# Double-buffering the routed row staging tile, with the pair pipeline unrolled by two on every engine that shares `slots`

A Trainium2 kernel in raw Bass, reviewed for correctness before it was run.

## The reference

~~~python
import numpy as np
import jax
import jax.numpy as jnp
def _softmax(x, axis=-1):
    return jax.nn.softmax(x, axis=axis)
def _gelu(x):
    return jax.nn.gelu(x, approximate=True)
def _silu(x):
    return jax.nn.silu(x)
def _sigmoid(x):
    return jax.nn.sigmoid(x)
def _layernorm(x, axis=-1, eps=1e-05):
    m = jnp.mean(x, axis=axis, keepdims=True)
    v = jnp.var(x, axis=axis, keepdims=True)
    return (x - m) / jnp.sqrt(v + eps)
def _scatter_add(tgt, idx, src, axis=0):
    return tgt.at[idx].add(src)
def _segment_sum(src, seg, n):
    return jax.ops.segment_sum(src, seg, n)
kernel_name = 'mk_flamingo_gated_d1_seqx_r4_c4e83a'
def setup_inputs(seed: int=0):
    np.random.seed(seed)
    _w = jnp.asarray
    def _rec_inputs():
        import jax
        import jax.numpy as jnp
        _rk = jax.random.key(seed)
        x = 7.22e-05 + 1 * jax.random.normal(jax.random.fold_in(_rk, 1), (8, 512, 256), jnp.float32)
        _lenS = 512 - jax.random.randint(jax.random.fold_in(_rk, 7), (8,), 0, max(1, 512 // 4) + 1, jnp.int32)
        _lenS2 = 512 - jax.random.randint(jax.random.fold_in(_rk, 8), (8,), 0, max(1, 512 // 4) + 1, jnp.int32)
        _ctx_1024P = jax.random.normal(jax.random.fold_in(_rk, 11), (8, 16, 256), jnp.float32)
        _ctx_1024c = jax.random.dirichlet(jax.random.fold_in(_rk, 511), 0.3 * jnp.ones((16,), jnp.float32), (8, 512))
        _ctx_1024t = jnp.einsum('bsk,bkd->bsd', _ctx_1024c, _ctx_1024P)
        _ctx_1024t = _ctx_1024t * jax.lax.rsqrt(jnp.mean(jnp.square(_ctx_1024t)) + 1e-12) * 0.953939
        ctx_1024 = 4.13588e-05 + 0.999923 * (_ctx_1024t + 0.3 * jax.random.normal(jax.random.fold_in(_rk, 611), (8, 512, 256), jnp.float32))
        _g = jax.random.normal(jax.random.fold_in(_rk, 9001), (2, 1), jnp.float32)
        _g = jnp.sign(_g) * jnp.maximum(jnp.abs(_g), 1.0) + (_g == 0) * 1.0
        g_xattn = _g[0]
        g_ffn = _g[1]
        return (x, ctx_1024, g_xattn, g_ffn)
    x, ctx_1024, g_xattn, g_ffn = _rec_inputs()
    def _L0_xattn_setup():
        import jax, jax.numpy as jnp
        import numpy as np
        D_EMB = 256
        N_HEADS = 16
        D_K = D_EMB // N_HEADS
        B, L = (4, 512)
        key = jax.random.key(seed)
        kx, kc, kq, kk, kv, ko = jax.random.split(key, 6)
        bound = float(np.sqrt(3.0 / D_EMB))
        uni = lambda k: jax.random.uniform(k, (D_EMB, D_EMB), jnp.float32, -bound, bound)
        return {'x': jax.random.normal(kx, (B, L, D_EMB), jnp.float32), 'context': jax.random.normal(kc, (B, L, D_EMB), jnp.float32), 'Wq': uni(kq), 'Wk': uni(kk), 'Wv': uni(kv), 'Wo': uni(ko)}
    _L0_xattn_all = _L0_xattn_setup()
    _L0_xattn_in = {k: v for k, v in _L0_xattn_all.items() if k in ('Wq', 'Wk', 'Wv', 'Wo')}
    del _L0_xattn_all
    def _L0_ffn_setup():
        import jax, jax.numpy as jnp
        import numpy as np
        H = 256
        I = 256
        E = 8
        key = jax.random.key(seed)
        ks = jax.random.split(key, 8)
        s = 0.02
        x = jax.random.normal(ks[0], (4, 512, H), dtype=jnp.float32)
        Wg = jax.random.normal(ks[1], (H, E), dtype=jnp.float32) * s
        bg = jnp.zeros((E,), dtype=jnp.float32)
        W1 = jax.random.normal(ks[2], (E, H, I), dtype=jnp.float32) * s
        b1 = jnp.zeros((E, I), dtype=jnp.float32)
        W2 = jax.random.normal(ks[3], (E, I, H), dtype=jnp.float32) * s
        b2 = jnp.zeros((E, H), dtype=jnp.float32)
        return {'x': x, 'Wg': Wg, 'bg': bg, 'W1': W1, 'b1': b1, 'W2': W2, 'b2': b2}
    _L0_ffn_all = _L0_ffn_setup()
    _L0_ffn_in = {k: v for k, v in _L0_ffn_all.items() if k in ('Wg', 'bg', 'W1', 'b1', 'W2', 'b2')}
    del _L0_ffn_all
    return {'x': x, 'ctx_1024': ctx_1024, 'g_xattn': g_xattn, 'g_ffn': g_ffn, 'L0_xattn_Wq': _L0_xattn_in['Wq'], 'L0_xattn_Wk': _L0_xattn_in['Wk'], 'L0_xattn_Wv': _L0_xattn_in['Wv'], 'L0_xattn_Wo': _L0_xattn_in['Wo'], 'L0_ffn_Wg': _L0_ffn_in['Wg'], 'L0_ffn_bg': _L0_ffn_in['bg'], 'L0_ffn_W1': _L0_ffn_in['W1'], 'L0_ffn_b1': _L0_ffn_in['b1'], 'L0_ffn_W2': _L0_ffn_in['W2'], 'L0_ffn_b2': _L0_ffn_in['b2']}
def reference(x, ctx_1024, g_xattn, g_ffn, L0_xattn_Wq, L0_xattn_Wk, L0_xattn_Wv, L0_xattn_Wo, L0_ffn_Wg, L0_ffn_bg, L0_ffn_W1, L0_ffn_b1, L0_ffn_W2, L0_ffn_b2):
    import jax
    import jax.numpy as jnp
    def _L0_xattn_ref(x, context, Wq, Wk, Wv, Wo):
        import jax, jax.numpy as jnp
        import numpy as np
        D_EMB = 256
        N_HEADS = 16
        D_K = D_EMB // N_HEADS
        B, L = (4, 512)
        b, length, d = x.shape
        Q = (x @ Wq.T).reshape(b, length, N_HEADS, D_K).swapaxes(-2, -1)
        K = (context @ Wk.T).reshape(b, length, N_HEADS, D_K).swapaxes(-2, -1)
        V = (context @ Wv.T).reshape(b, length, N_HEADS, D_K).swapaxes(-2, -1)
        qk = jnp.einsum('blih,bljh->blij', Q, K) / jnp.sqrt(jnp.asarray(D_K, x.dtype))
        attn = jax.nn.softmax(qk, axis=-1)
        valued = jnp.einsum('blij,bljh->blih', attn, V)
        concat = valued.swapaxes(-2, -1).reshape(b, length, d)
        return concat @ Wo.T
    def _L0_ffn_ref(x, Wg, bg, W1, b1, W2, b2):
        import jax, jax.numpy as jnp
        import numpy as np
        H = 256
        I = 256
        E = 8
        B, S, Hd = x.shape
        xf = x.reshape(-1, Hd)
        logits = xf @ Wg + bg
        gates = jax.nn.softmax(logits, axis=-1)
        idx = jnp.argmax(gates, axis=-1)
        h = jax.nn.gelu(jnp.einsum('th,ehi->tei', xf, W1) + b1, approximate=False)
        y = jnp.einsum('tei,eih->teh', h, W2) + b2
        out = jnp.take_along_axis(y, idx[:, None, None], axis=1)[:, 0, :]
        return out.reshape(B, S, Hd)
    x = x + jnp.tanh(g_xattn[0]) * _L0_xattn_ref(_layernorm(x, axis=-1), ctx_1024, L0_xattn_Wq, L0_xattn_Wk, L0_xattn_Wv, L0_xattn_Wo)
    x = x + jnp.tanh(g_ffn[0]) * _L0_ffn_ref(_layernorm(x, axis=-1), L0_ffn_Wg, L0_ffn_bg, L0_ffn_W1, L0_ffn_b1, L0_ffn_W2, L0_ffn_b2)
    return x
_drawn_inputs = setup_inputs
def setup_inputs(seed=0):
    import zlib
    import numpy as np
    out = dict(_drawn_inputs(seed))
    spreads = {'L0_ffn_bg': (0.0, 0.1), 'L0_ffn_b1': (0.0, 0.493), 'L0_ffn_b2': (0.0, 0.1)}
    factors = {}
    for name, (base, spread) in spreads.items():
        noise = np.random.default_rng([zlib.crc32(name.encode()), seed]).standard_normal(out[name].shape)
        drawn = base * np.exp(spread * noise) if base else spread * noise
        out[name] = jnp.asarray(drawn.astype(out[name].dtype))
    for name, factor in factors.items():
        out[name] = (out[name] * factor).astype(out[name].dtype)
    return out
~~~

## The kernel before

This version passed the check below.

Parts that the change does not touch are left out, as marked.

~~~python
from contextlib import ExitStack
import concourse.bass as bass
from concourse import mybir
ALU = mybir.AluOpType
ACT = mybir.ActivationFunctionType
AX = mybir.AxisListType
F32 = mybir.dt.float32
BF16 = mybir.dt.bfloat16
I32 = mybir.dt.int32
U32 = mybir.dt.uint32
P = 128
D = 256
KC = D // P
H = 16
EPS = 1e-5
GB = 4
T8 = 8
T_DVE = 2
E = 8
DE = D + E
RING = 8
ROW = D + 4
C_ID, C_TRI, C_MASK, C_REV, C_BASE, C_TRI8 = 0, P, 2 * P, 2 * P + 8, 2 * P + 16, 2 * P + 24
C_TOK = C_TRI8 + 64
C_NUM = C_TOK + 32
C_BLK = C_NUM + E * 32
C_END = C_BLK + 4
def wait(eng, sem, value):
    if isinstance(value, int) and value <= 0:
        return
    eng.wait_ge(sem, value)
def wait_apart(eng, sem, value, passed):
    if isinstance(value, int) and value <= 0:
        return
    eng.wait_ge(sem, value)
    eng.sem_inc(passed, 1)
class Steps:
    def __init__(self, eng, sem, call, per_call):
        self.eng, self.sem, self.base, self.per, self.at = eng, sem, call * per_call, per_call, 0
    def then(self, ins, passed=None):
        ins.then_inc(self.sem, 1)
        self.at += 1
        assert self.at <= self.per
        if passed is None:
            self.eng.wait_ge(self.sem, self.base + self.at)
        else:
            wait_apart(self.eng, self.sem, self.base + self.at, passed)
def flamingo_block(nc, x, x_t, ctx_t, g_x, g_f, w_kv, w_qg, w_o, wo_t, bg, w1b, w2, b2, consts, out):
    tokens = x.shape[0]
    tiles = tokens // P
    pairs = tiles // 2
    region = P + tokens
    blocks = tiles + E - 1
    x_v = x.rearrange("(p j) d -> p j d", p=P)
    rows = nc.dram_tensor("routed_rows", (E * region, ROW), F32).ap()
    with ExitStack() as stack:
        def sb(name, shape, dt=F32):
            return stack.enter_context(nc.sbuf_tensor("sb_" + name, shape, dt))
        def ps(name, shape):
            return stack.enter_context(nc.psum_tensor("ps_" + name, shape, F32))
        def sem(name):
            return stack.enter_context(nc.semaphore(name))
# ... lines 63 to 70 left out
        w2_sb = sb("w2", [P, E, KC, D])
        b2_sb = sb("b2", [P, E, D])
        gates = sb("gates", [P, 2])
        tg = sb("tg", [P, 2])
        tri = sb("tri", [P, P], BF16)
        ones = sb("ones", [P, P], BF16)
        neg_half = sb("neg_half", [P, 2])
        x_sb = sb("x", [P, tiles, D])
        ct = sb("ct", [P, KC, 2, P])
        st = sb("st", [P, 2, 6])
        mv = sb("mv", [P, 2, 2])
        ve = sb("ve", [P, 2])
        rstd = sb("rstd", [P, 2])
        xt = sb("xt", [P, KC, 2, P])
        q_n = sb("q_n", [P, 2, D])
        xg = sb("xg", [P, pairs, 2, E])
        y_q = sb("y_q", [P, 32, H])
        y_k = sb("y_k", [P, 32, H])
        y_v = sb("y_v", [P, 32, H])
        qt = sb("qt", [P, 32, H])
        kt = sb("kt", [P, 32, H])
        vt = sb("vt", [P, 32, H])
        kb = sb("kb", [P, 32, T8, H])
        vb = sb("vb", [P, 32, T8, H])
        mx = sb("mx", [P, 2, 32])
        pe_x = sb("pe_x", [P, 2, 512])
        sm = sb("sm", [P, 2, 32])
        rs = sb("rs", [P, 2, 32])
        rt = sb("rt", [P, 2, 32])
        at = sb("at", [P, 2, GB, 4, H])
        om = sb("om", [P, 2, H, 32])
        cn = sb("cn", [P, 2, H, H])
        ot = sb("ot", [P, KC, 2, P])
        xs = sb("xs", [P, 2, ROW])
        st1 = sb("st1", [P, 2, 6])
        ve1 = sb("ve1", [P, 2])
        lg = sb("lg", [P, 2, E])
        lm = sb("lm", [P, 2])
        le = sb("le", [P, 2, E])
        lw = sb("lw", [P, 2])
        oh = sb("oh", [P, 2, E])
        oh_b = sb("oh_b", [P, 2, E], BF16)
        base = sb("base", [P, E])
        rb = sb("rb", [P, 2, E])
        tot = sb("tot", [P, 2, E])
        pos = sb("pos", [P, 2])
        pos_i = sb("pos_i", [P, 2], U32)
        pad_row = sb("pad_row", [P, ROW])
        nbm = sb("nbm", [P, E, 32])
        nb = sb("nb", [P, E])
        cmm = sb("cmm", [P, E, E])
        cum = sb("cum", [P, 2, E])
        org = sb("org", [P, E])
        fin = sb("fin", [P, E])
        past = sb("past", [P, 2, E])
        mine = sb("mine", [P, 2, E])
        at_row = sb("at_row", [P, 2, E])
        slack = sb("slack", [P, E])
        lap = sb("lap", [P, 2])
        lap_d = sb("lap_d", [P, 2, 32], BF16)
        skip = sb("skip", [P, 64])
        tab_f = sb("tab_f", [P, 2, 2, 32])
        tab_t = sb("tab_t", [P, 2, 64])
        tab = sb("tab", [P, 2, 64], I32)
        w1_sb = [sb(f"w1_{i}", [P, KC * D + KC]) for i in range(RING)]
        xb = [sb(f"xb_{i}", [P, ROW]) for i in range(RING)]
        xbn = [sb(f"xbn_{i}", [P, D]) for i in range(2)]
        xbt = [sb(f"xbt_{i}", [P, KC, P]) for i in range(2)]
# ... lines 139 to 151 left out
        tanh_ok, mean_done, wqg_ok = sem("tanh_ok"), sem("mean_done"), sem("wqg_ok")
        wog_done, wog_ok = sem("wog_done"), sem("wog_ok")
        passed_dve, passed_pool = sem("passed_dve"), sem("passed_pool")
        ln_step, ln_var, ln_pow, qn_done = sem("ln_step"), sem("ln_var"), sem("ln_pow"), sem("qn_done")
        q_done, k_done, v_done = sem("q_done"), sem("k_done"), sem("v_done")
        yq_out, yk_out, yv_out = sem("yq_out"), sem("yk_out"), sem("yv_out")
        qt_done, kt_done, vt_done = sem("qt_done"), sem("kt_done"), sem("vt_done")
        qt_out, kt_out, vt_out = sem("qt_out"), sem("kt_out"), sem("vt_out")
        kb_done, vb_done = sem("kb_done"), sem("vb_done")
        score_done = sem("score_done")
        max_done, sub_done, exp_done = sem("max_done"), sem("sub_done"), sem("exp_done")
        at_done, at_out = sem("at_done"), sem("at_out")
        sum_done, inv_done, rt_done = sem("sum_done"), sem("inv_done"), sem("rt_done")
        av_done = sem("av_done")
        om_done = sem("om_done")
        cn_done, ot_done, ot_out, wo_done = sem("cn_done"), sem("ot_done"), sem("ot_out"), sem("wo_done")
        res_step, res_var, res_pow = sem("res_step"), sem("res_var"), sem("res_pow")
        pick_step, oh_done, rank_done = sem("pick_step"), sem("oh_done"), sem("rank_done")
        pos_step, rank_read, pos_done = sem("pos_step"), sem("rank_read"), sem("pos_done")
        routed = sem("routed")
        pad_in = sem("pad_in")
        tab_step, tab_done = sem("tab_step"), sem("tab_done")
        lap_done, lap_spread = sem("lap_done"), sem("lap_spread")
        xb_in = [sem(f"xb_in{i}") for i in range(RING)]
        w1_in = [sem(f"w1_in{i}") for i in range(RING)]
        xbn_done, xbt_done, xbt_out = sem("xbn_done"), sem("xbt_done"), sem("xbt_out")
        h_done, gelu_done = sem("h_done"), sem("gelu_done")
        y_done, yb_done, yf_done = sem("y_done"), sem("yb_done"), sem("yf_done")
        stored = [sem(f"stored{i}") for i in range(2)]
        ident = cst[:, C_ID:C_ID + P]
        block = stack.enter_context(nc.Block())
        def slots(eng, pre, slot):
            pre()
            slot(0)
            slot(1)
            with eng.Fori(2, pairs - 1) as k:
                slot(k)
            slot(pairs - 1)
            slot(pairs)
            slot(pairs + 1)
        def has(k, shift):
            return not isinstance(k, int) or 0 <= k + shift < pairs
        def block_slots(eng, slot, skew):
            for b in range(RING):
                slot(b, b, 0)
            with eng.Fori(1, blocks // RING) as turn:
                for q in range(RING):
                    slot(RING * turn + q, q, turn)
            for b in range(blocks - blocks % RING, blocks + skew):
                slot(b, b % RING, b // RING)
        def fetch_w1(eng, b, q):
            ex = eng.value_load(tab[0:1, 1, bass.ds(b, 1)], min_val=0, max_val=E - 1)
            wait(eng, gelu_done, b - RING + 1)
            eng.dma_start(w1_sb[q][:], w1b[bass.ds(ex, 1)].rearrange("a p f -> p (a f)")).then_inc(w1_in[q], 16)
        @block.sync
        def _(sp):
            def load_x(n):
                sp.wait_ge(x_in, 16 * n)
                sp.dma_start(x_sb[:, bass.ds(2 * n, 2), :], x_v[:, bass.ds(2 * n, 2), :]).then_inc(x_in, 16)
            def load(n):
                if has(n, 1):
                    load_x(n + 1)
                sp.wait_ge(v_done, n)
                sp.dma_start(ct[:].rearrange("p a b c -> p (a b c)"),
                             ctx_t[bass.ds(n, 1)].rearrange("a p f -> p (a f)")).then_inc(ct_in, 16)
                sp.wait_ge(q_done, n)
                sp.dma_start(xt[:].rearrange("p a b c -> p (a b c)"),
                             x_t[bass.ds(n, 1)].rearrange("a p f -> p (a f)")).then_inc(xt_in, 16)
            sp.dma_start(ct[:].rearrange("p a b c -> p (a b c)"), ctx_t[0]).then_inc(ct_in, 16)
            sp.dma_start(wkv[:, 0], w_kv[:, 0]).then_inc(wk_in, 16)
            sp.dma_start(wkv[:, 1], w_kv[:, 1]).then_inc(wv_in, 16)
            sp.dma_start(wqg[:], w_qg).then_inc(wq_in, 16)
            sp.dma_start(cst[:], consts).then_inc(cst_in, 16)
# ... lines 225 to 235 left out
            sp.dma_start(rows.rearrange("(e r) w -> r e w", e=E)[0:P],
                         pad_row[:].unsqueeze(1).broadcast_to([P, E, ROW])).then_inc(pad_in, 16)
            sp.dma_start(w2_sb[:], w2).then_inc(late_in, 16)
            sp.dma_start(b2_sb[:].rearrange("p e d -> p (e d)"), b2.partition_broadcast(P)).then_inc(late_in, 16)
            with sp.Fori(3, pairs - 1) as n:
                load(n)
            load(pairs - 1)
            sp.wait_ge(tab_done, 1)
            sp.wait_ge(routed, 32 * pairs)
            sp.wait_ge(pad_in, 16)
            def fetch(b, q, turn):
                row = sp.value_load(tab[0:1, 0, bass.ds(b, 1)], min_val=0, max_val=(E - 1) * region + tokens)
                wait(sp, yf_done, b - RING + 1)
# ... lines 249 to 255 left out
        def _(pe):
# ... lines 257 to 323 left out
                        last = pe.transpose(tr[s][:, g * P:(g + 1) * P],
                                            pe_x[:, s, g * P:(g + 1) * P], ident)
                    last.then_inc(at_done, 1)
            def values(n, s):
                pe.wait_ge(vb_done, n + 1)
                pe.wait_ge(at_out, 2 * n + s + 1)
                for g in range(GB):
                    for c in range(4):
                        i = (g * 4 + c) * 2 + s
                        q = s * 512 + g * P
                        last = pe.matmul(so[32 * c:32 * c + H, q:q + P], lhsT=at[:, s, g, c, :],
                                         rhs=vb[:, i, :, :].rearrange("p t h -> p (t h)"),
                                         start=True, stop=True)
                last.then_inc(av_done, 1)
            def transpose_o(n):
                pe.wait_ge(cn_done, n + 1)
                for kc in range(KC):
                    for s in range(2):
                        q = (kc * 2 + s) * P
                        last = pe.transpose(tr[1][:, q:q + P],
                                            cn[:, s, 8 * kc:8 * kc + 8, :].rearrange("p h i -> p (h i)"), ident)
                last.then_inc(ot_done, 1)
            def project_o(n, more):
                pe.wait_ge(ot_out, n + 1)
                if more:
                    pe.wait_ge(yv_out, n + 3)
                    pe.wait_ge(yk_out, n + 3)
                project(ot, wog, pr, DE, wo_done)
            def ranks(n):
                pe.wait_ge(oh_done, n + 1)
                rhs = oh_b[:].rearrange("p s e -> p (s e)")
                pe.matmul(rank_ps[:, 0:2 * E], lhsT=tri[:], rhs=rhs, start=True, stop=True)
                pe.matmul(rank_ps[:, 2 * E:4 * E], lhsT=ones[:], rhs=rhs, start=True, stop=True).then_inc(rank_done, 1)
            def slot(k):
                more = has(k, 1)
                first = isinstance(k, int) and k == 0
                if isinstance(k, int) and k == 1:
                    pe.wait_ge(consts_ok, 1)
                if more and not first:
                    project_k(k + 1)
                if has(k, 0):
                    scores(k)
                if has(k, -1):
                    transpose_o(k - 1)
                if has(k, -2):
                    ranks(k - 2)
                if isinstance(k, int) and k == 0:
                    pe.wait_ge(wog_ok, 1)
                if more:
                    project_v(k + 1)
                    transpose_k(k + 1)
                    project_q(k + 1)
                    transpose_v(k + 1)
                if has(k, -1):
                    project_o(k - 1, more)
                if has(k, 0):
                    transpose_a(k, more)
                if more:
                    transpose_q(k + 1)
                if has(k, 0):
                    values(k, 0)
                    values(k, 1)
            def pre():
                pe.wait_ge(wk_in, 16)
                project_k(0)
                pe.wait_ge(wq_in, 16)
                pe.wait_ge(zero_ok, 1)
# ... lines 391 to 407 left out
                transpose_q(0)
            slots(pe, pre, slot)
            def transpose_b(b, i):
                pe.wait_ge(xbn_done, b + 1)
# ... lines 412 to 414 left out
                last.then_inc(xbt_done, 1)
            def layer1(b, q, turn):
                i = q % 2
                pe.wait_ge(xbt_out, b + 1)
                pe.wait_ge(w1_in[q], 16 * (turn + 1))
                wait(pe, gelu_done, b - 1)
                for ic in range(KC):
# ... lines 422 to 441 left out
            transpose_b(1, 1)
            def expert_slot(b, q, turn):
                i = q % 2
                known = isinstance(b, int)
                if not known or b < blocks:
                    layer1(b, q, turn)
                if not known or b > 0:
                    layer2(b - 1, 1 - i)
# ... lines 450 to 453 left out
        def _(act):
# ... lines 455 to 467 left out
                wait(act, kb_done, 2 * n)
                act.copy(kt[:].rearrange("p a b -> p (a b)"), tr[0][:]).then_inc(kt_out, 1)
            def copy_vt(n):
                act.wait_ge(vt_done, n + 1)
                wait(act, vb_done, n)
                act.copy(vt[:].rearrange("p a b -> p (a b)"), tr[1][:]).then_inc(vt_out, 1)
            def spread(dst, src, first, end):
                for t in range(first, end):
                    last = act.activation(dst[:, :, t, :], src[:], ACT.Copy, scale=cst[:, C_MASK + t:C_MASK + t + 1])
                return last
            def spread_k(n, first, end):
                if first == T_DVE:
                    wait(act, score_done, 2 * n)
                    act.wait_ge(kt_out, n + 1)
                last = spread(kb, kt, first, end)
                if end == T8:
                    last.then_inc(kb_done, 1)
            def spread_v(n):
                wait(act, av_done, 2 * n)
                act.wait_ge(vt_out, n + 1)
                spread(vb, vt, 0, T8).then_inc(vb_done, 1)
            def exps(n, s):
                act.wait_ge(sub_done, 2 * n + s + 1)
                act.activation(pe_x[:, s, :], pe_x[:, s, :], ACT.Exp, scale=float(H) ** -0.5).then_inc(exp_done, 1)
            def copy_at(n, s):
                act.wait_ge(at_done, 2 * n + s + 1)
                wait(act, av_done, 2 * n)
                act.copy(at[:, s].rearrange("p g c i -> p (g c) i"),
                         tr[s][:].rearrange("p (q w) -> p q w", w=32)[:, :, 0:H]).then_inc(at_out, 1)
            def copy_ot(n):
                act.wait_ge(ot_done, n + 1)
                wait(act, wo_done, n)
                act.copy(ot[:].rearrange("p a b c -> p (a b c)"), tr[1][:]).then_inc(ot_out, 1)
            def slot(k):
                more = has(k, 1)
                if has(k, 0):
                    spread_v(k)
                    exps(k, 0)
                if has(k, -1):
                    copy_ot(k - 1)
                if has(k, 0):
                    exps(k, 1)
                if more:
                    copy_kt(k + 1)
                    spread_k(k + 1, T_DVE, 4)
                    scale_q(k + 1)
                    copy_vt(k + 1)
                    spread_k(k + 1, 4, 5)
                if has(k, 0):
                    copy_at(k, 0)
                    copy_at(k, 1)
                if more:
                    spread_k(k + 1, 5, 6)
                    copy_qt(k + 1)
                    spread_k(k + 1, 6, T8)
            def pre():
                copy_kt(0)
                spread_k(0, T_DVE, 5)
                scale_q(0)
                spread_k(0, 5, T8)
                copy_vt(0)
                copy_qt(0)
                act.wait_ge(gate_in, 48)
                act.activation(tg[:], gates[:], ACT.Tanh).then_inc(tanh_ok, 1)
            slots(act, pre, slot)
            def expert_slot(b, q, turn):
                i = q % 2
                known = isinstance(b, int)
# ... lines 536 to 557 left out
        def _(dve):
# ... lines 559 to 587 left out
                dve.transpose(y_q[:].rearrange("p t h -> p h t"),
                              q_n[:].rearrange("p s (h i) -> p h s i", h=H)).then_inc(yq_out, 1)
            def spread_k(n):
                dve.wait_ge(kt_out, n + 1)
                wait(dve, score_done, 2 * n)
                for t in range(T_DVE):
                    last = dve.tensor_scalar(kb[:, :, t, :], kt[:], cst[:, C_MASK + t:C_MASK + t + 1], None, ALU.mult)
                last.then_inc(kb_done, 1)
            def scores_of(s):
                return so[:, 512 * s:512 * (s + 1)].rearrange("p (t j) -> p t j", j=H)
            def largest(n, s):
                dve.wait_ge(score_done, 2 * n + s + 1)
                dve.tensor_reduce(mx[:, s, :], scores_of(s), AX.X, ALU.max).then_inc(max_done, 1)
            def shift(n, s):
                wait(dve, at_done, 2 * n)
                dve.wait_ge(max_done, 2 * n + s + 1)
                dve.tensor_tensor(pe_x[:, s, :].rearrange("p (t j) -> p t j", j=H), scores_of(s),
                                  mx[:, s, :].unsqueeze(2).broadcast_to([P, 32, H]), ALU.subtract).then_inc(sub_done, 1)
            def sums(n, s):
                dve.wait_ge(exp_done, 2 * n + s + 1)
                dve.tensor_reduce(sm[:, s, :], pe_x[:, s, :].rearrange("p (t j) -> p t j", j=H), AX.X, ALU.add).then_inc(sum_done, 1)
            def invert(n):
                dve.wait_ge(sum_done, 2 * n + 2)
                wait(dve, rt_done, n)
                dve.reciprocal(rs[:], sm[:]).then_inc(inv_done, 1)
            def turn_inverse(n):
                dve.wait_ge(inv_done, n + 1)
                wait(dve, cn_done, n)
                dve.transpose(rt[:].rearrange("p s t -> p (s t)"), rs[:].rearrange("p s t -> p (s t)")).then_inc(rt_done, 1)
            def turn_o(n, s):
                wait(dve, cn_done, n)
                dve.wait_ge(av_done, 2 * n + s + 1)
                dve.transpose(om[:, s], so[:, 512 * s:512 * (s + 1)].rearrange("p (t h) -> p h t", h=H)).then_inc(om_done, 1)
            def residual(n):
                step = Steps(dve, res_step, n, 3)
                dve.wait_ge(wo_done, n + 1)
                wait(dve, routed, 32 * n)
                pr_s = pr[:].rearrange("p (s c) -> p s c", s=2)
                dve.scalar_tensor_tensor(xs[:, :, 0:D], pr_s[:, :, 0:D], tg[:, 0:1],
                                         x_sb[:, bass.ds(2 * n, 2), :], ALU.mult, ALU.add)
                step.then(dve.scalar_tensor_tensor(lg[:], pr_s[:, :, D:DE], tg[:, 0:1],
                                                   xg[:, bass.ds(n, 1)].rearrange("p a s e -> p (a s) e"), ALU.mult, ALU.add))
                for s in range(2):
                    last = dve.bn_stats(st1[:, s, :], xs[:, s, 0:D])
                step.then(last, passed_dve)
                for s in range(2):
                    last = dve.bn_aggr(xs[:, s, D:D + 2], st1[:, s, :])
                step.then(last)
                dve.tensor_scalar(ve1[:], xs[:, :, D + 1], EPS, None, ALU.add).then_inc(res_var, 1)
                dve.tensor_copy(xs[:, :, D + 2], cst[:, bass.ds(C_TOK + 2 * n, 2)])
            def wide(ap):
                return ap.unsqueeze(1).broadcast_to([P, 2, E])
            def deep(ap):
                return ap.unsqueeze(2).broadcast_to([P, 2, E])
            def pick_1(n):
                dve.wait_ge(res_pow, n + 1)
                for s in range(2):
                    last = dve.scalar_tensor_tensor(lg[:, s, :], lg[:, s, :], xs[:, s, D + 1:D + 2],
                                                    bg_sb[:], ALU.mult, ALU.add)
                last.then_inc(pick_step, 1)
            def pick_2(n):
                dve.wait_ge(pick_step, 4 * n + 1)
                dve.tensor_reduce(lm[:], lg[:], AX.X, ALU.max).then_inc(pick_step, 1)
            def pick_3(n):
                dve.wait_ge(pick_step, 4 * n + 2)
                for s in range(2):
                    last = dve.scalar_tensor_tensor(le[:, s, :], lg[:, s, :], lm[:, s:s + 1], cst[:, C_REV:C_REV + E],
                                                    ALU.is_equal, ALU.mult)
                last.then_inc(pick_step, 1)
            def pick_4(n):
                dve.wait_ge(pick_step, 4 * n + 3)
                dve.tensor_reduce(lw[:], le[:], AX.X, ALU.max).then_inc(pick_step, 1)
            def pick_5(n):
                dve.wait_ge(pick_step, 4 * n + 4)
                wait(dve, rank_done, n)
                dve.tensor_tensor(oh[:], le[:], deep(lw[:]), ALU.is_equal)
                dve.tensor_tensor(oh_b[:], le[:], deep(lw[:]), ALU.is_equal).then_inc(oh_done, 1)
            def read_ranks(n):
                dve.wait_ge(rank_done, n + 1)
                dve.tensor_copy(tot[:].rearrange("p s e -> p (s e)"), rank_ps[:, 2 * E:4 * E])
                dve.tensor_tensor(rb[:], rank_ps[:, 0:2 * E].rearrange("p (s e) -> p s e", s=2), wide(base[:]),
                                  ALU.add).then_inc(rank_read, 1)
            def place_1(n):
                dve.wait_ge(rank_read, n + 1)
                dve.tensor_tensor(rb[:, 1, :], rb[:, 1, :], tot[:, 0, :], ALU.add)
                dve.tensor_tensor(base[:], base[:], tot[:, 0, :], ALU.add).then_inc(pos_step, 1)
            def place_2(n):
                dve.wait_ge(pos_step, 3 * n + 1)
                dve.tensor_tensor(rb[:], rb[:], oh[:], ALU.mult)
                dve.tensor_tensor(base[:], base[:], tot[:, 1, :], ALU.add).then_inc(pos_step, 1)
            def place_3(n):
                dve.wait_ge(pos_step, 3 * n + 2)
                dve.tensor_reduce(pos[:], rb[:], AX.X, ALU.add).then_inc(pos_step, 1)
            def place_4(n):
                dve.wait_ge(pos_step, 3 * n + 3)
                dve.tensor_copy(pos_i[:], pos[:]).then_inc(pos_done, 1)
            def slot(k):
                if has(k, 1):
                    stats_x_1(k + 1)
                if has(k, -2):
                    pick_4(k - 2)
                if has(k, 0):
                    largest(k, 0)
                if has(k, -2):
                    pick_5(k - 2)
                if has(k, 1):
                    stats_x_2(k + 1)
                if has(k, 0):
                    shift(k, 0)
                    largest(k, 1)
                if has(k, 1):
                    stats_x_3(k + 1)
                    turn_k(k + 1)
                if has(k, 0):
                    shift(k, 1)
                if has(k, -2):
                    read_ranks(k - 2)
                    place_1(k - 2)
                    place_2(k - 2)
                if has(k, 0):
                    sums(k, 0)
                if has(k, -2):
                    place_3(k - 2)
                if has(k, 1):
                    turn_v(k + 1)
                if has(k, -2):
                    place_4(k - 2)
                if has(k, 0):
                    sums(k, 1)
                    invert(k)
                if has(k, 1):
                    turn_q(k + 1)
                if has(k, 0):
                    turn_inverse(k)
                if has(k, 1):
                    spread_k(k + 1)
                if has(k, -1):
                    residual(k - 1)
                if has(k, 0):
                    turn_o(k, 0)
                if has(k, -1):
                    pick_1(k - 1)
                if has(k, 0):
                    turn_o(k, 1)
                if has(k, -1):
                    pick_2(k - 1)
                    pick_3(k - 1)
            def pre():
                step = Steps(dve, setup_step, 0, 3)
                dve.memset(neg_half[:], -0.5)
                dve.memset(ones[:], 1.0)
                dve.memset(mean_w[:], 1.0 / D)
                dve.memset(xs[:], 0.0)
                dve.memset(tab_f[:], 0.0)
                dve.memset(pad_row[:], 0.0)
                step.then(dve.memset(so[:], 0.0))
                dve.memset(pad_row[:, D + 2:D + 3], 2.0 * tokens)
                dve.sem_inc(zero_ok, 1)
                turn_k(0)
                dve.wait_ge(wq_in, 16)
                dve.wait_ge(mean_done, 1)
                dve.tensor_tensor(wqg_c[:], wqg[:], qg[:, 0:DE].unsqueeze(1).broadcast_to([P, KC, DE]),
                                  ALU.subtract).then_inc(wqg_ok, 1)
                stats_x_1(0)
                stats_x_2(0)
                stats_x_3(0)
                turn_v(0)
                dve.wait_ge(cst_in, 16)
                spread_k(0)
                turn_q(0)
                dve.tensor_copy(tri[:], cst[:, C_TRI:C_TRI + P])
                step.then(dve.tensor_copy(base[:], cst[:, C_BASE:C_BASE + E]))
                dve.sem_inc(consts_ok, 1)
                dve.wait_ge(wo_in, 32)
                dve.wait_ge(wog_done, 1)
                dve.tensor_copy(wog[:, :, D:DE], pr[:, 0:KC * E].rearrange("p (c e) -> p c e", c=KC)).then_inc(wog_ok, 1)
                dve.wait_ge(gate_in, 48)
                dve.wait_ge(tanh_ok, 1)
            slots(dve, pre, slot)
            step = Steps(dve, tab_step, 0, 15)
            step.then(dve.tensor_tensor(nbm[:], base[:].unsqueeze(2).broadcast_to([P, E, 32]),
                                        cst[:, C_NUM:C_NUM + E * 32].rearrange("p (e m) -> p e m", e=E), ALU.is_gt))
            step.then(dve.tensor_reduce(nb[:], nbm[:], AX.X, ALU.add))
            dve.scalar_tensor_tensor(org[:], nb[:], float(P), cst[:, C_BASE:C_BASE + E], ALU.mult, ALU.add)
            step.then(dve.tensor_tensor(cmm[:], nb[:].unsqueeze(1).broadcast_to([P, E, E]),
                                        cst[:, C_TRI8:C_TRI8 + 64].rearrange("p (a b) -> p a b", a=E), ALU.mult))
# ... lines 774 to 804 left out
            step.then(dve.tensor_scalar(skip[:], qg[:, 0:64], block_number(0, 0), 2.0 * tokens, ALU.is_gt, ALU.mult))
            def norm_b(b, q, turn):
                i = q % 2
                dve.wait_ge(xb_in[q], 16 * (turn + 1))
                wait(dve, xbt_done, b - 1)
                dve.tensor_scalar(xbn[i][:], xb[q][:, 0:D], xb[q][:, D:D + 1], xb[q][:, D + 1:D + 2],
                                  ALU.subtract, ALU.mult).then_inc(xbn_done, 1)
            def finish(b, q, nth):
                i = q % 2
                ex = dve.value_load(tab[0:1, 1, bass.ds(b, 1)], min_val=0, max_val=E - 1)
                dve.wait_ge(y_done, b + 1)
                wait(dve, stored[i], 16 * nth)
                dve.tensor_tensor(yo[i][:], so[:, 512 * i:512 * i + D],
                                  b2_sb[:, bass.ds(ex, 1), :].rearrange("p a d -> p (a d)"), ALU.add).then_inc(yb_done, 1)
                dve.tensor_tensor(tok_i[i][:], xb[q][:, D + 2:D + 3], skip[:, bass.ds(b, 1)], ALU.add)
                dve.wait_ge(yb_done, b + 1)
                dve.scalar_tensor_tensor(yf[i][:], yo[i][:], tg[:, 1:2], xb[q][:, 0:D], ALU.mult, ALU.add).then_inc(yf_done, 1)
            dve.wait_ge(late_in, 32)
            for b in range(3):
                norm_b(b, b, 0)
            def expert_slot(b, q, turn):
                known = isinstance(b, int)
                if not known or b + 3 < blocks:
                    norm_b(b + 3, (q + 3) % RING, turn + (q + 3) // RING)
                if not known or b > 0:
                    finish(b - 1, (q - 1) % RING, RING // 2 * turn + (q - 1) // 2)
            block_slots(dve, expert_slot, 1)
        @block.gpsimd
        def _(pool):
            def pow_x(n):
                pool.wait_ge(ln_var, n + 1)
                wait(pool, qn_done, n)
                pool.tensor_tensor(rstd[:], ve[:], neg_half[:], ALU.pow).then_inc(ln_pow, 1)
            def pow_x1(n):
                pool.wait_ge(res_var, n + 1)
                pool.tensor_tensor(xs[:, :, D + 1], ve1[:], neg_half[:], ALU.pow).then_inc(res_pow, 1)
            def divide(n):
                pool.wait_ge(rt_done, n + 1)
                pool.wait_ge(om_done, 2 * n + 2)
                wait(pool, ot_done, n)
                for s in range(2):
                    last = pool.tensor_tensor(cn[:, s], om[:, s, :, 0:H],
                                              rt[:, s, 0:H].unsqueeze(1).broadcast_to([P, H, H]), ALU.mult)
                last.then_inc(cn_done, 1)
            def route(n):
                pool.wait_ge(pos_done, n + 1)
                wait_apart(pool, res_pow, n + 1, passed_pool)
                for s in range(2):
                    pool.indirect_dma_start(rows, bass.IndirectOffsetOnAxis(ap=pos_i[:, s:s + 1], axis=0),
                                            xs[:, s, :], None).then_inc(routed, 16)
            def slot(k):
                if has(k, -1):
                    divide(k - 1)
                if has(k, 1):
                    pow_x(k + 1)
                if has(k, -2):
                    route(k - 2)
                if has(k, -1):
                    pow_x1(k - 1)
            def pre():
                pool.wait_ge(zero_ok, 1)
                pow_x(0)
            slots(pool, pre, slot)
            def store(b, q, turn):
                i = q % 2
                wait_apart(pool, yf_done, b + 1, passed_pool)
                pool.indirect_dma_start(out, bass.IndirectOffsetOnAxis(ap=tok_i[i][:, 0:1], axis=0),
                                        yf[i][:], None, bounds_check=tokens - 1, oob_is_err=False).then_inc(stored[i], 16)
            block_slots(pool, store, 0)
def kernel(x, ctx_1024, g_xattn, g_ffn, L0_xattn_Wq, L0_xattn_Wk, L0_xattn_Wv, L0_xattn_Wo, L0_ffn_Wg,
           L0_ffn_bg, L0_ffn_W1, L0_ffn_b1, L0_ffn_W2, L0_ffn_b2):
    import concourse.bacc as bacc
    import numpy as np
    from concourse.bass_utils import run_bass_kernel_spmd
    a = {k: np.asarray(v) for k, v in locals().items() if k in (
        "x", "ctx_1024", "g_xattn", "g_ffn", "L0_xattn_Wq", "L0_xattn_Wk", "L0_xattn_Wv", "L0_xattn_Wo",
        "L0_ffn_Wg", "L0_ffn_bg", "L0_ffn_W1", "L0_ffn_b1", "L0_ffn_W2", "L0_ffn_b2")}
    shape = a["x"].shape
    tokens = shape[0] * shape[1]
    tiles = tokens // P
    pairs = tiles // 2
    region = P + tokens
    def chunked(w):
        return np.moveaxis(w.reshape(w.shape[:-2] + (KC, P, w.shape[-1])), -3, -2)
    ctx_t = a["ctx_1024"].reshape(P, pairs, 2, KC, P).transpose(1, 4, 3, 2, 0).reshape(pairs, P, KC * 2 * P)
    x_t = a["x"].reshape(P, pairs, 2, KC, P).transpose(1, 4, 3, 2, 0).reshape(pairs, P, KC * 2 * P)
    w_kv = np.stack([chunked(a[f"L0_xattn_W{n}"].T) for n in "kv"], axis=1)
    w_qg = chunked(np.concatenate([a["L0_xattn_Wq"].T, a["L0_ffn_Wg"]], axis=1))
    w1 = chunked(a["L0_ffn_W1"]).reshape(E, P, KC * D)
    b1 = a["L0_ffn_b1"].reshape(E, KC, P).transpose(0, 2, 1)
    w1b = np.concatenate([w1, b1], axis=2)
    w2 = chunked(a["L0_ffn_W2"]).transpose(1, 0, 2, 3)
# ... lines 897 to 915 left out
    aps = [nc.dram_tensor(k, v.shape, mybir.dt.from_np(v.dtype), kind="ExternalInput").ap() for k, v in ins.items()]
    out = nc.dram_tensor("out_rows", (tokens, D), F32, kind="ExternalOutput").ap()
# ... lines 918 to 921 left out
~~~

## The change

The first half of the kernel stages each pair's residual rows in `xs` and scatters them to `routed_rows` by indirect DMA. With one `xs` tile, `residual(n)` had to wait until the scatter of pair n-1 had finished. The change gives `xs` two buffers selected by pair parity, unrolls the slot loop by two so that the parity is static, and relaxes the wait by one pair. The vector engine can then build the next pair's rows while the previous scatter is still running.

~~~diff
--- before.py
+++ after.py
@@ -100,9 +100,9 @@
         at = sb("at", [P, 2, GB, 4, H])
         om = sb("om", [P, 2, H, 32])
         cn = sb("cn", [P, 2, H, H])
         ot = sb("ot", [P, KC, 2, P])
-        xs = sb("xs", [P, 2, ROW])
+        xs = [sb(f"xs_{i}", [P, 2, ROW]) for i in range(2)]
         st1 = sb("st1", [P, 2, 6])
         ve1 = sb("ve1", [P, 2])
         lg = sb("lg", [P, 2, E])
         lm = sb("lm", [P, 2])
@@ -181,15 +181,15 @@
         ident = cst[:, C_ID:C_ID + P]
         block = stack.enter_context(nc.Block())
         def slots(eng, pre, slot):
             pre()
-            slot(0)
-            slot(1)
-            with eng.Fori(2, pairs - 1) as k:
-                slot(k)
-            slot(pairs - 1)
-            slot(pairs)
-            slot(pairs + 1)
+            slot(0, 0)
+            slot(1, 1)
+            with eng.Fori(1, pairs // 2 - 1) as turn:
+                slot(2 * turn, 0)
+                slot(2 * turn + 1, 1)
+            for k in range(pairs - 2, pairs + 2):
+                slot(k, k % 2)
         def has(k, shift):
             return not isinstance(k, int) or 0 <= k + shift < pairs
         def block_slots(eng, slot, skew):
             for b in range(RING):
@@ -353,9 +353,9 @@
                 pe.wait_ge(oh_done, n + 1)
                 rhs = oh_b[:].rearrange("p s e -> p (s e)")
                 pe.matmul(rank_ps[:, 0:2 * E], lhsT=tri[:], rhs=rhs, start=True, stop=True)
                 pe.matmul(rank_ps[:, 2 * E:4 * E], lhsT=ones[:], rhs=rhs, start=True, stop=True).then_inc(rank_done, 1)
-            def slot(k):
+            def slot(k, q):
                 more = has(k, 1)
                 first = isinstance(k, int) and k == 0
                 if isinstance(k, int) and k == 1:
                     pe.wait_ge(consts_ok, 1)
@@ -497,9 +497,9 @@
             def copy_ot(n):
                 act.wait_ge(ot_done, n + 1)
                 wait(act, wo_done, n)
                 act.copy(ot[:].rearrange("p a b c -> p (a b c)"), tr[1][:]).then_inc(ot_out, 1)
-            def slot(k):
+            def slot(k, q):
                 more = has(k, 1)
                 if has(k, 0):
                     spread_v(k)
                     exps(k, 0)
@@ -617,12 +617,12 @@
             def turn_o(n, s):
                 wait(dve, cn_done, n)
                 dve.wait_ge(av_done, 2 * n + s + 1)
                 dve.transpose(om[:, s], so[:, 512 * s:512 * (s + 1)].rearrange("p (t h) -> p h t", h=H)).then_inc(om_done, 1)
-            def residual(n):
+            def residual(n, xs):
                 step = Steps(dve, res_step, n, 3)
                 dve.wait_ge(wo_done, n + 1)
-                wait(dve, routed, 32 * n)
+                wait(dve, routed, 32 * n - 32)
                 pr_s = pr[:].rearrange("p (s c) -> p s c", s=2)
                 dve.scalar_tensor_tensor(xs[:, :, 0:D], pr_s[:, :, 0:D], tg[:, 0:1],
                                          x_sb[:, bass.ds(2 * n, 2), :], ALU.mult, ALU.add)
                 step.then(dve.scalar_tensor_tensor(lg[:], pr_s[:, :, D:DE], tg[:, 0:1],
@@ -638,9 +638,9 @@
             def wide(ap):
                 return ap.unsqueeze(1).broadcast_to([P, 2, E])
             def deep(ap):
                 return ap.unsqueeze(2).broadcast_to([P, 2, E])
-            def pick_1(n):
+            def pick_1(n, xs):
                 dve.wait_ge(res_pow, n + 1)
                 for s in range(2):
                     last = dve.scalar_tensor_tensor(lg[:, s, :], lg[:, s, :], xs[:, s, D + 1:D + 2],
                                                     bg_sb[:], ALU.mult, ALU.add)
@@ -680,9 +680,9 @@
                 dve.tensor_reduce(pos[:], rb[:], AX.X, ALU.add).then_inc(pos_step, 1)
             def place_4(n):
                 dve.wait_ge(pos_step, 3 * n + 3)
                 dve.tensor_copy(pos_i[:], pos[:]).then_inc(pos_done, 1)
-            def slot(k):
+            def slot(k, q):
                 if has(k, 1):
                     stats_x_1(k + 1)
                 if has(k, -2):
                     pick_4(k - 2)
@@ -721,13 +721,13 @@
                     turn_inverse(k)
                 if has(k, 1):
                     spread_k(k + 1)
                 if has(k, -1):
-                    residual(k - 1)
+                    residual(k - 1, xs[1 - q])
                 if has(k, 0):
                     turn_o(k, 0)
                 if has(k, -1):
-                    pick_1(k - 1)
+                    pick_1(k - 1, xs[1 - q])
                 if has(k, 0):
                     turn_o(k, 1)
                 if has(k, -1):
                     pick_2(k - 1)
@@ -736,9 +736,10 @@
                 step = Steps(dve, setup_step, 0, 3)
                 dve.memset(neg_half[:], -0.5)
                 dve.memset(ones[:], 1.0)
                 dve.memset(mean_w[:], 1.0 / D)
-                dve.memset(xs[:], 0.0)
+                for i in range(2):
+                    dve.memset(xs[i][:], 0.0)
                 dve.memset(tab_f[:], 0.0)
                 dve.memset(pad_row[:], 0.0)
                 step.then(dve.memset(so[:], 0.0))
                 dve.memset(pad_row[:, D + 2:D + 3], 2.0 * tokens)
@@ -834,9 +835,9 @@
             def pow_x(n):
                 pool.wait_ge(ln_var, n + 1)
                 wait(pool, qn_done, n)
                 pool.tensor_tensor(rstd[:], ve[:], neg_half[:], ALU.pow).then_inc(ln_pow, 1)
-            def pow_x1(n):
+            def pow_x1(n, xs):
                 pool.wait_ge(res_var, n + 1)
                 pool.tensor_tensor(xs[:, :, D + 1], ve1[:], neg_half[:], ALU.pow).then_inc(res_pow, 1)
             def divide(n):
                 pool.wait_ge(rt_done, n + 1)
@@ -845,23 +846,23 @@
                 for s in range(2):
                     last = pool.tensor_tensor(cn[:, s], om[:, s, :, 0:H],
                                               rt[:, s, 0:H].unsqueeze(1).broadcast_to([P, H, H]), ALU.mult)
                 last.then_inc(cn_done, 1)
-            def route(n):
+            def route(n, xs):
                 pool.wait_ge(pos_done, n + 1)
                 wait_apart(pool, res_pow, n + 1, passed_pool)
                 for s in range(2):
                     pool.indirect_dma_start(rows, bass.IndirectOffsetOnAxis(ap=pos_i[:, s:s + 1], axis=0),
                                             xs[:, s, :], None).then_inc(routed, 16)
-            def slot(k):
+            def slot(k, q):
                 if has(k, -1):
                     divide(k - 1)
                 if has(k, 1):
                     pow_x(k + 1)
                 if has(k, -2):
-                    route(k - 2)
+                    route(k - 2, xs[q])
                 if has(k, -1):
-                    pow_x1(k - 1)
+                    pow_x1(k - 1, xs[1 - q])
             def pre():
                 pool.wait_ge(zero_ok, 1)
                 pow_x(0)
             slots(pool, pre, slot)
~~~

## The check

The check is the build for the chip, then a run in the instruction-level simulator with its race detector on. The run must end, and the outputs must be finite and agree with the reference within bounds. The ways it can end:

A. it passes
B. a data race: two accesses to the same memory (SBUF, PSUM or DRAM) that nothing orders, a PSUM bank conflict among them
C. a semaphore race: a wait that different increments can meet, or an increment or clear that is not ordered with a wait and can change what the wait sees
D. deadlock or hang: instructions wait on each other for ever, whether the build finds the cycle, the simulator stops, or the run times out
E. NaN or inf turns up in an output or on the way
F. wrong values: finite, but they differ from the reference by more than the check allows
G. a read of memory that was never written or still holds another tile's data, or an access out of bounds
H. the build refuses the kernel: no space, an operand or instruction that the hardware rules do not allow, or a check of the builder such as low-precision accumulation
I. the chip stops the program with an error

## The review, before the run

**Trip counts.** Tokens are 4096, so tiles = 32 and pairs = 16. Slots 0 and 1 are peeled. `Fori(1, pairs // 2 - 1)` runs turn 1..6 and covers slots 2..13, and the tail covers 14..17. All 18 slots run once, on all four engines that share `slots`. Symbolic slots stay within `has` bounds: k-2 >= 0 and k+1 <= 14. Safe.

**Parity.** Residual, `pick_1` and `pow_x1` handle n = k-1 with `xs[1 - q]`. Route handles n = k-2 with `xs[q]`. Both resolve to `xs[n % 2]`, in the peeled slots and the tail too. Safe.

**Initialisation and space.** Both buffers are cleared in `pre`, so the unused last column is defined. The extra 2080 bytes per partition fit easily. Safe.

**Other single buffers.** `lg`, `le`, `lm`, `lw`, `st1`, `rb` and `base` are handled on DVE, with its order and steps unchanged. `ve1` is read by `pow_x1(n)`, and `pick_1(n)` waits on `res_pow` before the next residual rewrites it. `oh_b` is guarded by `rank_done`. Safe.

**`xs` reuse and the `routed` semaphore.** `residual(n)` overwrites the buffer that `route(n-2)` reads. It now waits `wait(dve, routed, 32 * n - 32)`. Each route issues two DMAs, each adding 16, so routes 0..n-2 sum to exactly 32n-32. The number is right only if no later route can contribute.

The old wait, 32n, needed every increment that could have been issued, so it was exact. Now take n = 2, DVE slot 3:
- `place_4(1)` runs first and raises `pos_done` to 2, which lets Pool issue `route(1)`.
- DVE then reaches `residual(2)` and waits for `routed` >= 32.
- Nothing has waited for `route(0)`: `residual(1)` asked for 0 and skipped its wait.
- Up to four DMAs, 64 counts, are therefore in flight against a wait for 32.

One DMA of `route(0)` and one of `route(1)` can meet it while the other half of `route(0)` still reads `xs[0]`. The same holds for every later n, because `residual(n-1)` only proves `route(n-3)` finished.

Sharing Pool's queue does not help. The Trainium skill's "DMA: Bandwidth & Descriptors" says completion is not FIFO per issuing engine, and asks for one semaphore per in-flight slot. The other DMA semaphores used in the loops follow that rule: `stored` has one semaphore per parity, `xb_in` and `w1_in` one per ring slot, and `load_x` waits `x_in` at 16n before adding to it. `routed` is now the exception.

**`pos_i`.** It is still one tile. `place_4(n+1)` rewrites it in DVE slot n+3, and `route(n)` uses it as its offset operand. Formerly `residual(n+1)` had waited for `routed` >= 32(n+1), so `route(n)` was complete. Now it waits only for 32n. The remaining order runs from Pool issuing `route(n)`, to `pow_x1(n+1)`, to `res_pow`, to `pick_1(n+1)`. That suffices if Pool reads the offsets when it issues the DMA. If the read belongs to the DMA itself, this is a data race, first at `place_4(1)` against `route(0)`.

**End of phase.** SP waits `routed` at 32 * pairs = 512, the full total. Exact.

**Deadlock.** The relaxed wait asks for less than before and no new wait was added. Unlikely.

**Numerics.** The arithmetic is unchanged.

**Least trust:** `wait(dve, routed, 32 * n - 32)` on one semaphore shared by two routes in flight, followed by the single `pos_i`. The repair is one `routed` semaphore and one `pos_i` per parity.

Chances: A 0.13, B 0.34, C 0.46, D 0.01, E 0.01, F 0.02, G 0.01, H 0.02, I 0.00.

Forecast: C

## The result

The version failed with a data race.

~~~text
RaceCondition: Single-core race (core 0)
WRITE(sb_pos_i) without proper synchronization with prior op READ(sb_pos_i) that updates routed to 16, but this WRITE only waited on routed >= 0.
Prior Instruction I-4687 :  PL DMACopy out=[dt.float32@routed_rows_set:[[260, 33792], [1, 260]]] in=[dt.float32@sb_xs_0_set:[[520, 128], [1, 260]], dt.uint32@sb_pos_i_set:[[2, 128], [1, 1]], R[Pool_last_index_4685]] queue=qPoolDynamic mode=Copy oob_is_err=True cce_op=AluOpType.bypass single_packet=False ant_dge_precooked=False  update:S[routed]+=16
Current Instruction I-3607 : DVE TensorCopy wait:S[pos_step]>=R[DVE_tmp_3504] out=[dt.uint32@sb_pos_i_set:[[2, 128], [1, 2]]] in=[dt.float32@sb_pos_set:[[2, 128], [1, 2]]]  update:S[pos_done]++1
~~~

## The repair

A later version passed the same check. Against the failing version:

~~~diff
--- before.py
+++ after.py
@@ -674,18 +674,19 @@
             def place_2(n):
                 dve.wait_ge(pos_step, 3 * n + 1)
                 dve.tensor_tensor(rb[:], rb[:], oh[:], ALU.mult)
                 dve.tensor_tensor(base[:], base[:], tot[:, 1, :], ALU.add).then_inc(pos_step, 1)
             def place_3(n):
                 dve.wait_ge(pos_step, 3 * n + 2)
                 dve.tensor_reduce(pos[:], rb[:], AX.X, ALU.add).then_inc(pos_step, 1)
             def place_4(n):
                 dve.wait_ge(pos_step, 3 * n + 3)
+                wait(dve, routed, 32 * n)
                 dve.tensor_copy(pos_i[:], pos[:]).then_inc(pos_done, 1)
             def slot(k, q):
                 if has(k, 1):
                     stats_x_1(k + 1)
                 if has(k, -2):
                     pick_4(k - 2)
                 if has(k, 0):
                     largest(k, 0)
                 if has(k, -2):
~~~

## Why

The fault is in what the relaxed line no longer covers: `wait(dve, routed, 32 * n - 32)` in `residual`. The wait it replaced, `wait(dve, routed, 32 * n)`, guarded two tiles. One was `xs`, which the change doubled. The other was `pos_i`, which stayed a single tile.

**Before the change.** `place_4(n)` runs in DVE slot n+2. `residual(n)` runs one slot earlier and waited for `routed` >= 32n, the full total of routes 0..n-1. When `place_4(n)` wrote `pos_i`, the scatters that use it as their offset operand had finished.

**After the change.** `residual(n)` proves at most routes 0..n-2, so `route(n-1)` may still be in flight when `place_4(n)` writes.

**How the message comes about:**
- Slot 2: `place_4(0)` raises `pos_done` to 1, and Pool issues the two DMAs of `route(0)`. The first reads one half of `xs[0]` and one column of `pos_i`, and takes `routed` to 16. This is the prior instruction.
- Slot 2, later: `residual(1)` asks for 32 * 1 - 32 = 0. Slot 2 lies in the `Fori`, so this is a real wait on a computed 0, and it orders nothing.
- Slot 3: `place_4(1)` writes both columns of `pos_i`. In DVE order it comes before `residual(2)`, whose wait for 32 would be the first with effect.

The vector engine had therefore waited only on `routed >= 0`. The write cannot be `place_4(0)`, because `route(0)` waits for that one. It cannot be `place_4(2)`, which follows `residual(2)`.

A path does exist from `route(0)` through `pow_x1(1)`, `res_pow` and `pick_1(1)` to `place_4(1)`. It starts when Pool has issued the DMA, and the checker counts the read of `pos_i` as the DMA's own until `routed` rises.

**The repair.** One line in `place_4`, `wait(dve, routed, 32 * n)`, makes the write of pair n wait for all of routes 0..n-1. It cures the fault:
- Only routes 0..n-1 can have been issued at that point, because `route(n)` needs the `pos_done` that this `place_4(n)` is about to give. The most `routed` can reach is 32n, so the wait is exact.
- It also makes the `xs` reuse sound. `residual(n)` runs in slot n+1, after `place_4(n-1)`, which has just waited for 32n - 32. That is the value `residual(n)` asks for, so its own wait is now redundant.

The shared semaphore is thus no longer ambiguous at any wait by DVE. The second `xs` buffer still buys overlap: the wait for `route(n-1)` has moved from `residual(n)` in slot n+1 to `place_4(n)` in slot n+2. The loop unrolling, the parity selection and the doubled memset have nothing to do with the fault and are unchanged.

A second `pos_i` and one `routed` semaphore per parity, as the review proposed, would be a wider repair (not run).

**Not settled.** The run stopped at `pos_i`. It does not show whether the checker would also have objected to `residual(2)` waiting for 32 with up to 64 counts in flight. No timing is shown.

## On a chip

Nothing shown says when the Pool queue's descriptor generation reads the offset tile, so harm through `pos_i` is possible but not established: a late read would send rows of pair n-1 to the positions of pair n. The failing version's mixed count on `routed` is a hazard of its own, since "DMA: Bandwidth & Descriptors" in the Trainium skill reports stale data in one trn2 test program where a later DMA's increments filled the count awaited for an earlier one on a shared semaphore; here `residual(2)` could overwrite `xs[0]` while `route(0)` still reads it.

## The review in hindsight

The review named the failing pair exactly, "first at `place_4(1)` against `route(0)`", but made it conditional on "If the read belongs to the DMA itself" and forecast C on the shared count.

Two things in the code could have turned that round. `finish` writes `tok_i[i]`, the offset operand of the store, only after `wait(dve, stored[i], 16 * nth)`, so in that phase no offset tile is rewritten before its scatter completes (the same wait also guards `yf[i]`). And in DVE slot 3 `place_4(1)` comes before `residual(2)`, so the `pos_i` hazard arises earlier than the semaphore one.

One detail is wrong. The review says `residual(1)` "skipped its wait", but that call is inside the `Fori`, so its value is not a Python integer and a wait on 0 is emitted. The effect is the same.

The arithmetic on `routed` is sound on the code, though no run shows the checker raising it.

## What to carry to other kernels

When one buffer is doubled and its wait relaxed by a trip, list every tile that the old wait protected, including the offset operands of an indirect DMA. Each tile left single still needs the old bound, or something else that proves its last reader complete, somewhere before its own next write. For a compute instruction, ordering after the issue of a DMA does not stand in for its completion semaphore. Check also that the relaxed count can be met only by the DMAs meant, since two in flight can mix their increments on one semaphore.
